# A change to a kernel

A Trainium2 kernel in raw Bass. Each change is traced through the code before it is run; then its result is given, and at the end why.

## The inputs

From the reference program:

~~~python
kernel_name = 'mk_conv_attn_hybrid_d2_conv_nchw384_bd3b13'
~~~

The reference program's inputs, by name, type and shape:

~~~text
x: float32 [8, 384, 32, 32]
L0_conv_norm_w: float32 [384]
L0_conv_in_proj_w: float32 [768, 384]
L0_conv_conv1d_w: float32 [384, 4]
L0_conv_conv1d_b: float32 [384]
L0_conv_x_proj_w: float32 [56, 384]
L0_conv_dt_proj_w: float32 [384, 24]
L0_conv_dt_proj_b: float32 [384]
L0_conv_A_log: float32 [384, 16]
L0_conv_D_param: float32 [384]
L0_conv_out_proj_w: float32 [384, 384]
L0_conv_scale_mod: float32 [1]
L0_conv_dw_w: float32 [384, 3, 3]
L0_conv_dw_b: float32 [384]
L0_conv_res_scale: float32 [1]
L1_attn_Wq: float32 [384, 384]
L1_attn_bq: float32 [384]
L1_attn_Wk: float32 [384, 384]
L1_attn_bk: float32 [384]
L1_attn_Wv: float32 [384, 384]
L1_attn_bv: float32 [384]
L1_attn_Wo: float32 [384, 384]
L1_attn_bo: float32 [384]
L1_ffn_c_fc_1: float32 [1536, 32]
L1_ffn_c_fc_2: float32 [1, 12]
L1_ffn_c_proj_1: float32 [32, 1536]
L1_ffn_c_proj_2: float32 [12, 1]
~~~

## The kernel

This version passes the check below. Parts that the changes do not touch are left out, as marked.

~~~python
from contextlib import ExitStack
import concourse.bass as bass
from concourse import mybir
F32 = mybir.dt.float32
BF16 = mybir.dt.bfloat16
ALU = mybir.AluOpType
ACT = mybir.ActivationFunctionType
AX = mybir.AxisListType.X
NB, C, HH, WW = 8, 384, 32, 32
L = HH * WW
KT = C // 128
HALF = L // 2
NS = 16
NTAP = 4
RANK = 24
NH, DH = 6, 64
QT = L // 128
FF = 1536
NF = FF // 128
KI = 32
WP = WW + 2
UP = L + 2 * (NTAP - 1)
ROWS = 2 * NS * KT
DROWS = NS * KT
VK = KT - 1
VROWS = 2 * NS * VK
(V_NW, V_CB, V_DTB, V_D, V_DWB, V_BQ, V_BK, V_BV, V_BO) = range(9)
V_CW, V_DW, V_A = 9, 13, 22
NV = V_A + NS
GROUPS = []
# ... lines 31 to 34 left out
NG = len(GROUPS)
NPJ = 20
FGRP = 3
NFG = NF // FGRP
ITEMS = (
    [("ln_mean", 0, 0.8), ("ln_var", 0, 0.9), ("ln_scale", 0, 0.9)]
    + [("proj", t, 0.75) for t in range(NPJ)]
    + [x for p in range(NG + 1) for x in (("scores", p, 0.9), ("values", p, 0.9))]
    + [("ctx_t", g, 0.4) for g in range(6)]
# ... lines 44 to 49 stand in the diff
    out, at = [[] for _ in range(ROWS)], 0.0
    for kind, n, w in ITEMS:
        out[min(ROWS - 1, int(at * ROWS / total))].append((kind, n))
# ... lines 53 to 58 stand in the diff
            return ctx.enter_context(nc.sbuf_tensor(name, shape, dt))
        def sem(name):
            return ctx.enter_context(nc.semaphore(name))
        vec = sb("vec", [128, KT, NV])
# ... lines 63 to 68 left out
        rs_col, g_col, eps6, eps5, bq_s = tiny[:, 0:1], tiny[:, 1:2], tiny[:, 2:3], tiny[:, 3:4], tiny[:, 4:7]
# ... lines 70 to 80 left out
        xres = sb("xres", [128, KT, L])
        delta = sb("delta", [128, KT, L])
        du_f = sb("du_f", [128, KT, L])
# ... lines 84 to 86 left out
        dA = [sb(f"dA{i}", [128, L]) for i in range(2)]
        hb = [sb(f"hb{i}", [128, L]) for i in range(3)]
        b_sb = sb("b_sb", [128, L])
        bc3 = [sb(f"bc3_{d}", [96, L], BF16) for d in range(2)]
        narrow = sb("narrow", [128, L])
# ... lines 92 to 97 stand in the diff
        area0 = sb("area0", [128, KT * HH * WP + KT * 2 * WP])
        area1 = sb("area1", [128, KT * UP])
        area2 = sb("area2", [128, KT * L])
        prob = sb("prob", [128, L])
        pt = sb("pt", [128, L])
        def tiled(area):
            return area[:, 0:KT * L].rearrange("p (k t) -> p k t", k=KT)
        ip_w = xn_area[:, 0:KT * 2 * C].rearrange("p (k e) -> p k e", k=KT)
# ... lines 106 to 111 stand in the diff
        sq_of = [tiled(area0), tiled(area2)]
        lnx_of = [xn1, xn2]
        qT, kT, ctxT = tiled(area0), tiled(area1), tiled(area0)
        vtok = area2[:, :].rearrange("p (j c) -> p j c", j=QT)
        ctxk = xn_area[:, :].rearrange("p (j c) -> p j c", j=QT)
        hid = area0[:, 0:2 * FGRP * HALF].rearrange("p (s f t) -> p s f t", s=2, f=FGRP)
        pB = ctx.enter_context(nc.psum_tensor("pB", [128, L], F32))
        pC = ctx.enter_context(nc.psum_tensor("pC", [128, L], F32))
        pW = ctx.enter_context(nc.psum_tensor("pW", [128, 4, HALF], F32))
# ... lines 121 to 132 stand in the diff
        b_ready, c_ready, bsb_ready, da_ready, m1_done, m1p_done, scan_done, m2_done, y_done = (
            sem(n) for n in ("b_ready", "c_ready", "bsb_ready", "da_ready", "m1_done", "m1p_done", "scan_done", "m2_done", "y_done"))
        yz_ready, op_ready, xa_ready = (sem(n) for n in ("yz_ready", "op_ready", "xa_ready"))
        ln_mean, ln_xc, ln_sq, ln_var, ln_log, ln_rs, ln_xn = (
            sem(n) for n in ("ln_mean", "ln_xc", "ln_sq", "ln_var", "ln_log", "ln_rs", "ln_xn"))
        pj_ready, pj_evac, s_ready, nmax_ready, p_ready, tr_ready, pt_ready, pv_done, rinv_ready, ctx_ready = (
            sem(n) for n in ("pj_ready", "pj_evac", "s_ready", "nmax_ready", "p_ready", "tr_ready", "pt_ready",
                             "pv_done", "rinv_ready", "ctx_ready"))
        ct_ready, ct_evac, wo_ready, wo_add = (sem(n) for n in ("ct_ready", "ct_evac", "wo_ready", "wo_add"))
        xr_ready, xr_evac, fc_ready, h_ready, r_done, r_evac, fo_ready, x2_ready = (
            sem(n) for n in ("xr_ready", "xr_evac", "fc_ready", "h_ready", "r_done", "r_evac", "fo_ready",
                             "x2_ready"))
        def at(per, b, n):
# ... lines 146 to 155 stand in the diff
            return ap if d == 0 else ap[:, ::-1]
# ... lines 157 to 167 stand in the diff
                             (prob[0:KI, 0:2 * C], k32[:, :]),
                             (small[0:12, 2:3], fc2[:, :]),
# ... lines 170 to 175 left out
                             (v_w[:, :, :], wv.rearrange("(k p) e -> p k e", p=128)),
                             (o_w[:, :, :], wo.rearrange("(k p) e -> p k e", p=128)),
# ... lines 178 to 196 stand in the diff
            pe.wait_ge(consts_in, NCONST)
            rep = prob[0:12, C:2 * C]
            for k in range(KT):
                pe.matmul(pW[:, 0, k:k + 1], rep[:, 128 * k:128 * k + 128], small[0:12, 2:3], start=True, stop=True)
            pe.matmul(pW[0:KI, 1, 0:C], small[0:12, 3:4].broadcast_to([12, KI]), rep, start=True, stop=True)
            pe.wait_ge(prep_pool, 1)
            pe.matmul(pW[:, 2, 0:2], small[0:1, 32:33].broadcast_to([1, 128]), small[0:1, 0:2],
                      start=True, stop=True).then_inc(prep_pe, 1)
            pe.wait_ge(prep_dve, 1)
            def project(bank, w, cols, src, toks, done):
# ... lines 207 to 212 stand in the diff
                mm.then_inc(done, 1)
            def step_sizes(b, d):
                for k in range(KT):
                    bank = (pB, pC)[k % 2]
# ... lines 217 to 239 left out
            def spread_c(b, d, n):
                if n:
                    pe.wait_ge(m2_done, at(ROWS, b, DROWS * d + KT * n))
                spread(b, d, n, pC, NS + n, c_ready)
            def item(kind, n, b):
                a = b - 1
                if kind == "ln_mean":
                    for c in range(2):
                        if n == 0:
                            pe.wait_ge(xa_ready, at(6, a, 6))
                            if isinstance(b, int):
                                pe.wait_ge(xd_evac, at(4, NB, 0))
                            else:
                                pe.wait_ge(xd_evac, at(4, b, 4))
                        else:
                            pe.wait_ge(wo_add, at(6, a, 6))
                        average(pW[:, 2 * c, :], xa, slice(c * HALF, (c + 1) * HALF), ln_mean)
                elif kind == "ln_var":
                    for c in range(2):
# ... lines 259 to 332 left out
                elif kind == "mlp":
# ... lines 334 to 349 left out
                    if q >= 1:
# ... lines 351 to 353 left out
                        for f in range(FGRP):
                            ft = FGRP * (q - 1) + f
                            mm = pe.matmul(pW[0:KI, 3, :], pr_w[:, ft, :], hid[:, (g - 1) % 2, f, :],
                                           start=(ft == 0), stop=(ft == NF - 1))
                        mm.then_inc(r_done, 1)
                elif kind == "mlp_out":
                    pe.wait_ge(r_evac, at(2, a, n + 1))
                    for m in range(KT):
# ... lines 362 to 389 stand in the diff
                        for c in range(2):
                            for k in range(KT):
                                mm = pe.matmul(pW[0:56, 2 * d + c, :], xp_w[:, k, :],
                                               uc[d][:, k, c * HALF:(c + 1) * HALF], start=(k == 0), stop=(k == KT - 1))
                        mm.then_inc(xd_ready, 1)
                if layer0:
                    for d in range(2):
# ... lines 397 to 420 stand in the diff
        def _(act):
            act.wait_ge(consts_in, NCONST)
            act.wait_ge(prep_pool, 3)
            act.activation(vec[:, :, V_A:V_A + NS], vec[:, :, V_A:V_A + NS], ACT.Exp).then_inc(prep_act, 1)
            act.copy(ident_bf[:, :], ident)
            act.copy(causal_bf[:, :], early[:, 0:128])
            act.copy(sel_bf[:, :], early[:, 128:160]).then_inc(prep_act, 1)
# ... lines 428 to 446 stand in the diff
                act.wait_ge(scan_done, at(ROWS, b, r - 1))
                if r % DROWS < KT:
# ... lines 449 to 457 stand in the diff
                if kind == "ln_var" and early:
                    for c in range(2):
                        if n == 0:
                            if isinstance(b, int):
                                act.wait_ge(du_ready, at(6, NB, 0))
                            else:
                                act.wait_ge(du_ready, at(6, b, 3))
                        act.wait_ge(ln_xc, at(4, a, 2 * n + c + 1))
                        toks = slice(c * HALF, (c + 1) * HALF)
                        act.activation(sq_of[n][:, :, toks], lnx_of[n][:, :, toks], ACT.Square).then_inc(ln_sq, 1)
                elif kind == "ln_scale" and early:
                    for c in range(2):
                        act.wait_ge(ln_var, at(4, a, 2 * n + c + 1))
                        act.activation(prob[:, c * HALF:(c + 1) * HALF], pW[:, 2 * c + 1, :], ACT.Ln,
                                       bias=eps5).then_inc(ln_log, 1)
# ... lines 473 to 521 left out
                elif kind == "mlp" and not early:
                    c, q = n // (NFG + 1), n % (NFG + 1)
                    g = c * NFG + q
                    if q < NFG:
                        act.wait_ge(fc_ready, at(2 * NFG, a, g + 1))
                        if g >= 2:
                            act.wait_ge(r_done, at(2 * NFG, a, g - 1))
                        act.activation(hid[:, g % 2, :, :], pW[:, 0:FGRP, :], ACT.Gelu).then_inc(h_ready, 1)
# ... lines 530 to 560 stand in the diff
                            act.activation(uc[d][:, k, :], uc[d][:, k, :], ACT.Silu,
# ... lines 562 to 568 stand in the diff
                            .then_inc(xd_evac, 1)
                    for d in range(2):
                        step_sizes(b, d)
# ... lines 572 to 587 stand in the diff
        @block.vector
        def _(dve):
            dve.memset(eps6, 1e-6)
# ... lines 591 to 604 left out
            def step_sizes(b, d):
                for k in range(KT):
# ... lines 607 to 611 left out
                    dve.wait_ge(sp_ready, at(6, b, 3 * d + k + 1))
                    dve.tensor_tensor(delta[:, k, :], delta[:, k, :], dA[k % 2][:, :], ALU.add)\
                       .then_inc(delta_ready, 1)
                for k in range(KT):
# ... lines 616 to 623 stand in the diff
                dve.wait_ge(y_done, at(ROWS, b, r - 2))
                if n == 0:
                    dve.wait_ge(du_ready, at(6, b, 3 * d + k + 1))
                    dve.wait_ge(split_step, at(10, b, 10))
                dve.tensor_tensor(hb[r % 3][:, :], du[d][:, k, :], pB[:, :], ALU.mult).then_inc(m1_done, 1)
# ... lines 629 to 637 left out
            def output_row(b, r, n, k, d):
                if k == 0:
                    dve.wait_ge(c_ready, at(2 * NS, b, NS * d + n + 1))
                dve.wait_ge(scan_done, at(ROWS, b, r + 1))
                dve.tensor_tensor(hb[r % 3][:, :], hb[r % 3][:, :], pC[:, :], ALU.mult).then_inc(m2_done, 1)
            def item(kind, n, b, early):
                a = b - 1
                if kind == "ln_mean" and not early:
                    for c in range(2):
                        toks = slice(c * HALF, (c + 1) * HALF)
                        if n == 0:
                            if isinstance(b, int):
                                dve.wait_ge(ip_ready, at(12, NB, 0))
                            else:
                                dve.wait_ge(ip_ready, at(12, b, 12))
                        dve.wait_ge(ln_mean, at(4, a, 2 * n + c + 1))
                        dve.tensor_tensor(lnx_of[n][:, :, toks], xa[:, :, toks],
                                          pW[:, 2 * c:2 * c + 1, :].broadcast_to([128, KT, HALF]),
                                          ALU.subtract).then_inc(ln_xc, 1)
                elif kind == "values" and early and n < NG:
                    dve.wait_ge(s_ready, at(NG, a, n + 1))
                    if n >= 2:
                        dve.wait_ge(p_ready, at(NG, a, n - 1))
                    for t, (h, i, c0) in enumerate(GROUPS[n]):
                        st = 2 * (n % 2) + t
                        mx = dve.tensor_reduce(stat[:, 0, st:st + 1], pS[:, c0:c0 + 128 * (i + 1)], AX, ALU.max,
                                               negate=True)
                    mx.then_inc(nmax_ready, 1)
                elif kind == "values" and not early and n:
                    g = n - 1
                    st, nt = 2 * (g % 2), len(GROUPS[g])
                    dve.wait_ge(p_ready, at(NG, a, g + 1))
                    dve.reciprocal(stat[:, 2, st:st + nt], stat[:, 1, st:st + nt]).then_inc(rinv_ready, 1)
                    dve.wait_ge(rinv_ready, at(NG, a, g + 1))
                    dve.wait_ge(pv_done, at(NG, a, g + 1))
                    for t, (h, i, c0) in enumerate(GROUPS[g]):
                        cx = dve.tensor_scalar(ctxk[:, i, DH * h:DH * h + DH], pW[:, 3, DH * t:DH * t + DH],
                                               stat[:, 2, st + t:st + t + 1], None, ALU.mult)
                    cx.then_inc(ctx_ready, 1)
                elif kind == "wo" and not early:
                    m, c = n // 2, n % 2
                    toks = slice(c * HALF, (c + 1) * HALF)
                    dve.wait_ge(wo_ready, at(6, a, n + 1))
                    dve.scalar_tensor_tensor(out=xa[:, m, toks], in0=pW[:, n % 4, :], scalar=vec[:, m, V_BO:V_BO + 1],
                                             in1=xa[:, m, toks], op0=ALU.add, op1=ALU.add).then_inc(wo_add, 1)
                elif kind == "mlp_out" and not early:
                    toks = slice(n * HALF, (n + 1) * HALF)
# ... lines 685 to 720 stand in the diff
                                step = 12 * d + KT * j + k
                                off = j if d == 0 else 2 * (NTAP - 1) - j
# ... lines 723 to 729 stand in the diff
                                else:
                                    dve.wait_ge(cv_step, at(24, b, step - 2))
                                    dve.scalar_tensor_tensor(out=uc[d][:, k, :], in0=src, scalar=w,
                                                             in1=uc[d][:, k, :], op0=ALU.mult, op1=ALU.add)\
# ... lines 734 to 740 stand in the diff
                    for d in range(2):
                        rest, parts = hb[d][0:32, :], bc3[d]
                        dve.wait_ge(xd_evac, at(4, b, 2 * d + 1))
                        dve.wait_ge(c_ready, at(2 * NS, b, 0))
# ... lines 745 to 752 left out
                    for d in range(2):
                        for k in range(KT):
# ... lines 755 to 761 stand in the diff
                                dve.wait_ge(yd_ready, at(6, b, k + 1))
                                dve.scalar_tensor_tensor(out=y[:, k, :], in0=uc[1][:, k, :], scalar=dcol,
                                                         in1=y[:, k, :], op0=ALU.mult, op1=ALU.add)\
                                   .then_inc(yd_ready, 1)
                    for d in range(2):
                        if d == 1:
                            dve.wait_ge(yd_ready, at(6, b, 6))
# ... lines 769 to 775 stand in the diff
                            if before:
# ... lines 777 to 800 stand in the diff
        @block.gpsimd
        def _(pool):
# ... lines 803 to 805 left out
            def item(kind, n, b):
                a = b - 1
                if kind == "ln_scale":
                    for c in range(2):
                        toks = slice(c * HALF, (c + 1) * HALF)
                        pool.wait_ge(ln_rs, at(4, a, 2 * n + c + 1))
# ... lines 812 to 825 stand in the diff
                                if n:
                                    pool.wait_ge(y_done, at(ROWS, b, r))
                                else:
                                    pool.wait_ge(du_ready, at(6, b, 3 * d + KT))
                                    pool.wait_ge(split_step, at(10, b, 10))
                                    pool.wait_ge(y_done, at(ROWS, b, r))
                                pool.wait_ge(bsb_ready, at(2 * NS, b, NS * d + n + 1))
                                pool.tensor_tensor(hb[last % 3][:, :], du[d][:, VK, :], b_sb[:, :], ALU.mult)\
                                    .then_inc(m1p_done, 1)
                            pool.wait_ge(m2_done, at(ROWS, b, r + 1))
                            if r < KT:
                                pool.wait_ge(yd_ready, at(6, b, 6))
                            else:
# ... lines 839 to 845 stand in the diff
    import numpy as np
# ... lines 847 to 863 left out
    at = {n[8:]: np.asarray(v) for n, v in inputs.items() if n.startswith("L1_attn_")}
# ... lines 865 to 893 left out
~~~

## The check

Each version is built for the chip and then run in the instruction-level simulator with its race detector on. The run must end, and the outputs must be finite and agree with the reference within bounds. A version can fail by a data race, a semaphore race, a deadlock, NaN or inf, wrong values, a read of memory that it has not written, or a refusal by the build. The simulator fills memory that was never written with NaN and refuses most reads of bytes that still belong to an earlier tile. The race detector takes semaphore waits and drains, with what follows from them, as order. Queue order serves between TensorE's matmuls and transposes, except in the row-tile case below; on another engine it does not order a compute instruction's write after an earlier compute instruction's read, whatever the distance. It also counts as data races, when nothing orders them, two engines on one PSUM bank and 32-partition quadrant, reads included; two matmuls from different row tiles of one tiling mode into one bank and quadrant; and two Pool instructions in which different Q7 cores both read or both write the same 16 partitions, the cores being counted from each operand's start partition. A wait on an engine's compute instruction covers its earlier compute instructions. Most reads of SBUF or PSUM bytes last written under another tensor's name are refused, padding included.

## Change 1, to the kernel above

~~~diff
--- before.py
+++ after.py
@@ -44,6 +44,7 @@
     + [("wo", t, 0.75) for t in range(6)]
     + [("ln_mean", 1, 0.8), ("ln_var", 1, 0.9), ("ln_scale", 1, 0.9), ("mlp_in", 0, 1.5)]
     + [x for c in range(2) for x in [("mlp", c * (NFG + 1) + q, 1.4) for q in range(NFG + 1)] + [("mlp_out", c, 1.0)]]
+    + [("next_square", 0, 0.8), ("next_mean", 0, 1.0), ("next_norm", 0, 1.0)]
 )
 def slots():
     total = sum(w for _, _, w in ITEMS)
@@ -53,6 +54,10 @@
         at += w
     return out
 SLOTS = slots()
+NEXT = ("next_square", "next_mean", "next_norm")
+ALONE = [(kind, n) for kind, n, _ in ITEMS if kind not in NEXT]
+def beside(r, layer1, more):
+    return [(kind, n) for kind, n in SLOTS[r] if more or kind not in NEXT] if layer1 else []
 def hybrid_block(nc, x, chan, scal, k128, k32, w_in, w_x, w_dt, w_out, wq, wk, wv, wo, fc1, fc2, pr1, pr2, out):
     with ExitStack() as ctx:
         def sb(name, shape, dt=F32):
@@ -92,6 +97,7 @@
         xr = narrow[0:KI, :]
         dtr = [narrow[32:32 + RANK, :], narrow[96:96 + RANK, :]]
         rr = narrow[64:64 + KI, :]
+        soft = [dA[0], dA[1], b_sb]
         early = du_f[:, 0, 0:256]
         xa = sb("xa", [128, KT, L])
         xn_area = sb("xn_area", [128, KT * L])
@@ -106,6 +112,8 @@
         xnp = area0[:, :].rearrange("p (k h w) -> p k h w", k=KT, h=HH + 2)
         up = area1[:, :].rearrange("p (k t) -> p k t", k=KT)
         uc_f = tiled(area2)
+        xnext, xsq, rstd = tiled(area2), tiled(area1), prob
+        gate = du_f
         uc = [uc_f, uc_b]
         du = [du_f, uc_b]
         xn1, xn2 = tiled(xn_area), tiled(area1)
@@ -121,12 +129,12 @@
         pS = pW[:, 0:2, :].rearrange("p b t -> p (b t)")
         consts_in, prep_act, prep_dve, prep_pe, prep_pool = (
             sem(n) for n in ("consts_in", "prep_act", "prep_dve", "prep_pe", "prep_pool"))
-        x_in, win_in, out_dma = (sem(n) for n in ("x_in", "win_in", "out_dma"))
+        x_in, xn_in, win_in, out_dma = (sem(n) for n in ("x_in", "xn_in", "win_in", "out_dma"))
         pad_zero, sq_ready, ms_ready, ms_log, rstd_ready, xn_ready, ip_ready, ip_evac = (
             sem(n) for n in ("pad_zero", "sq_ready", "ms_ready", "ms_log", "rstd_ready", "xn_ready", "ip_ready",
                              "ip_evac"))
-        dw_step, sig_ready, loc_ready, xres_ready, cv_step, uc_ready = (
-            sem(n) for n in ("dw_step", "sig_ready", "loc_ready", "xres_ready", "cv_step", "uc_ready"))
+        dw_step, dwt_ready, dwp_step, sig_ready, loc_ready, xres_ready, cv_step, uc_ready = (
+            sem(n) for n in ("dw_step", "dwt_ready", "dwp_step", "sig_ready", "loc_ready", "xres_ready", "cv_step", "uc_ready"))
         xd_ready, xd_evac, split_step, yd_ready = (sem(n) for n in ("xd_ready", "xd_evac", "split_step", "yd_ready"))
         dt_ready, relu_done, sp_abs, sp_exp, sp_ready, delta_ready, du_ready = (
             sem(n) for n in ("dt_ready", "relu_done", "sp_abs", "sp_exp", "sp_ready", "delta_ready", "du_ready"))
@@ -146,10 +154,11 @@
             v = b * per + n
             return max(v, 0) if isinstance(v, int) else v
         def samples(eng, iteration):
-            iteration(0, True, False)
-            with eng.Fori(1, NB) as b:
-                iteration(b, True, True)
-            iteration(NB, False, True)
+            iteration(0, True, False, True)
+            with eng.Fori(1, NB - 1) as b:
+                iteration(b, True, True, True)
+            iteration(NB - 1, True, True, False)
+            iteration(NB, False, True, False)
         def rows(d):
             return [(d * DROWS + n * KT + k, n, k) for n in range(NS) for k in range(KT)]
         def flow(d, ap):
@@ -157,11 +166,10 @@
         block = ctx.enter_context(nc.Block())
         @block.sync
         def _(sp):
-            def load_x(b):
-                sp.wait_ge(xa_ready, at(6, b, 0))
-                sp.dma_start(xres[:, :, :], x[b].rearrange("(k p) t -> p k t", p=128)).then_inc(x_in, 16)
+            def load_next(b):
+                sp.dma_start(xnext, x[b].rearrange("(k p) t -> p k t", p=128)).then_inc(xn_in, 16)
             sp.dma_start(ip_w, w_in.rearrange("(k p) e -> p k e", p=128)).then_inc(win_in, 16)
-            load_x(0)
+            load_next(0)
             for dst, src in ((vec[:, :, :], chan.rearrange("(k p) v -> p k v", p=128)),
                              (consts[:, :], k128[:, 0:256]), (early[:, :], k128[:, 256:512]),
                              (small[0:1, 0:2], scal[:, :]),
@@ -178,19 +186,27 @@
                              (fc_w, fc1[:, :]),
                              (pr_w[:, :, :], pr1.rearrange("(f p) i -> p f i", p=128))):
                 sp.dma_start(dst, src).then_inc(consts_in, 16)
-            def iteration(b, layer0, layer1):
-                if layer0 and not (isinstance(b, int) and b == 0):
-                    load_x(b)
+            def iteration(b, layer0, layer1, more):
+                if layer0:
+                    sp.wait_ge(xa_ready, at(6, b, 0))
+                    sp.dma_start(xres[:, :, :], x[b].rearrange("(k p) t -> p k t", p=128)).then_inc(x_in, 16)
                 if layer1:
-                    if layer0:
+                    if more:
                         sp.wait_ge(ct_evac, at(6, b, 0))
                         sp.dma_start(ip_w, w_in.rearrange("(k p) e -> p k e", p=128)).then_inc(win_in, 16)
+                        sp.wait_ge(ln_var, at(4, b, 0))
+                        load_next(b + 1)
                     sp.wait_ge(x2_ready, at(2, b, 0))
                     a = b - 1
                     sp.dma_start(out[a].rearrange("(k p) t -> p k t", p=128), xa[:, :, :]).then_inc(out_dma, 16)
+                elif more:
+                    sp.wait_ge(du_ready, at(6, b, 3))
+                    load_next(b + 1)
             samples(sp, iteration)
             sp.wait_ge(out_dma, 16 * NB)
-            sp.wait_ge(win_in, 16 * NB)
+            sp.wait_ge(win_in, 16 * (NB - 1))
+            sp.wait_ge(xn_in, 16 * NB)
+            sp.wait_ge(x_in, 16 * NB)
         NCONST = 17 * 16
         @block.tensor
         def _(pe):
@@ -207,6 +223,24 @@
                 for k in range(KT):
                     mm = pe.matmul(bank, w[:, k, cols], src[:, k, toks], start=(k == 0), stop=(k == KT - 1))
                 mm.then_inc(done, 1)
+            def in_project(b, part):
+                if part == 0:
+                    pe.wait_ge(xn_ready, at(3, b, 3))
+                    pe.wait_ge(rstd_ready, at(1, b, 1))
+                    pe.wait_ge(win_in, 16 if isinstance(b, int) else at(16, b, 0))
+                else:
+                    pe.wait_ge(xa_ready, at(6, b, 0))
+                for t in range(6 * part, 6 * part + 6):
+                    m, c = t // 2, t % 2
+                    if t % 6 >= 4:
+                        pe.wait_ge(ip_evac, at(12, b, t - 3))
+                    elif t >= 6:
+                        pe.wait_ge(ip_evac, at(12, b, 6))
+                    for k in range(KT):
+                        mm = pe.matmul(pW[:, t % 4, :], ip_w[:, k, 128 * m:128 * m + 128],
+                                       xnp[:, k, 1 + 16 * c:17 + 16 * c, 1:1 + WW],
+                                       start=(k == 0), stop=(k == KT - 1))
+                    mm.then_inc(ip_ready, 1)
             def average(bank, src, toks, done):
                 for k in range(KT):
                     mm = pe.matmul(bank, ones_c, src[:, k, toks], start=(k == 0), stop=(k == KT - 1))
@@ -362,28 +396,18 @@
                         mm = pe.matmul(pW[:, m, :], kout_w[:, 128 * m:128 * m + 128],
                                        rr[:, n * HALF:(n + 1) * HALF], start=True, stop=True)
                     mm.then_inc(fo_ready, 1)
-            def iteration(b, layer0, layer1):
+                elif kind == "next_mean":
+                    pe.wait_ge(x2_ready, at(2, b, 0))
+                    pe.wait_ge(xd_evac, at(4, b + 1, 0))
+                    pe.wait_ge(sq_ready, at(3, b + 1, 3))
+                    for c in range(2):
+                        average(pW[:, c, :], xsq, slice(c * HALF, (c + 1) * HALF), ms_ready)
+            def iteration(b, layer0, layer1, more):
                 if layer0:
-                    pe.wait_ge(m2_done, at(ROWS, b, 0))
-                    pe.wait_ge(sq_ready, at(3, b, 3))
-                    for c in range(2):
-                        average(pB[:, c * HALF:(c + 1) * HALF], uc_f,
-                                slice(c * HALF, (c + 1) * HALF), ms_ready)
-                    pe.wait_ge(xn_ready, at(3, b, 3))
-                    if isinstance(b, int):
-                        pe.wait_ge(win_in, 16)
-                    else:
-                        pe.wait_ge(win_in, at(16, b, 0))
-                    pe.wait_ge(xa_ready, at(6, b, 0))
-                    for t in range(12):
-                        m, c = t // 2, t % 2
-                        if t >= 4:
-                            pe.wait_ge(ip_evac, at(12, b, t - 3))
-                        for k in range(KT):
-                            mm = pe.matmul(pW[:, t % 4, :], ip_w[:, k, 128 * m:128 * m + 128],
-                                           xnp[:, k, 1 + 16 * c:17 + 16 * c, 1:1 + WW],
-                                           start=(k == 0), stop=(k == KT - 1))
-                        mm.then_inc(ip_ready, 1)
+                    if isinstance(b, int) and b == 0:
+                        item("next_mean", 0, -1)
+                        in_project(0, 0)
+                    in_project(b, 1)
                     pe.wait_ge(ip_evac, at(12, b, 12))
                     for d in range(2):
                         pe.wait_ge(uc_ready, at(6, b, 3 * d + 3))
@@ -397,24 +421,29 @@
                         step_sizes(b, d)
                         spread_b(b, d, 0)
                         for r, n, k in rows(d):
-                            if layer1:
-                                for kind, i in SLOTS[r]:
-                                    item(kind, i, b)
+                            for kind, i in beside(r, layer1, more):
+                                item(kind, i, b)
                             if k == 1 and n + 1 < NS:
                                 spread_b(b, d, n + 1)
                             if k == 0:
                                 spread_c(b, d, n)
+                    if more:
+                        if not layer1:
+                            item("next_mean", 0, b)
+                        in_project(b + 1, 0)
                     for t in range(6):
                         m, c = t // 2, t % 2
                         if t == 0:
                             pe.wait_ge(yz_ready, at(3, b, 3))
                             pe.wait_ge(x2_ready, at(2, b, 0))
+                            if more:
+                                pe.wait_ge(ip_evac, at(12, b + 1, 6))
                         if t >= 4:
                             pe.wait_ge(xa_ready, at(6, b, t - 3))
                         project(pW[:, t % 4, :], op_w, slice(128 * m, 128 * m + 128), y,
                                 slice(c * HALF, (c + 1) * HALF), op_ready)
                 else:
-                    for kind, i, _ in ITEMS:
+                    for kind, i in ALONE:
                         item(kind, i, b)
             samples(pe, iteration)
         @block.scalar
@@ -428,19 +457,20 @@
             act.wait_ge(prep_dve, 1)
             def step_sizes(b, d):
                 for k in range(KT):
-                    t = dA[k % 2]
-                    if k < 2:
+                    if k == 0:
                         act.wait_ge(scan_done, at(ROWS, b, DROWS * d))
-                        act.wait_ge(xn_ready, at(3, b, 3))
-                    else:
-                        act.wait_ge(delta_ready, at(6, b, 3 * d + 1))
+                        act.wait_ge(m1p_done, at(2 * NS, b, NS * d))
+                        if d == 0:
+                            act.wait_ge(delta_ready, at(6, b, 0))
                     act.wait_ge(dt_ready, at(6, b, 3 * d + k + 1))
-                    act.activation(t[:, :], (pB, pC)[k % 2][:, :], ACT.Abs,
+                    act.activation(soft[k][:, :], (pB, pC)[k % 2][:, :], ACT.Abs,
                                    bias=vec[:, k, V_DTB:V_DTB + 1]).then_inc(sp_abs, 1)
+                for k in range(KT):
                     act.wait_ge(sp_abs, at(6, b, 3 * d + k + 1))
-                    act.activation(t[:, :], t[:, :], ACT.Exp, scale=-1.0).then_inc(sp_exp, 1)
+                    act.activation(soft[k][:, :], soft[k][:, :], ACT.Exp, scale=-1.0).then_inc(sp_exp, 1)
+                for k in range(KT):
                     act.wait_ge(sp_exp, at(6, b, 3 * d + k + 1))
-                    act.activation(t[:, :], t[:, :], ACT.Ln, bias=1.0).then_inc(sp_ready, 1)
+                    act.activation(soft[k][:, :], soft[k][:, :], ACT.Ln, bias=1.0).then_inc(sp_ready, 1)
             def decay(b, r):
                 d, k = r // DROWS, r % KT
                 n = r % DROWS // KT
@@ -449,9 +479,32 @@
                     act.wait_ge(delta_ready, at(6, b, 3 * d + 3))
                 act.activation(dA[r % 2][:, :], delta[:, k, :], ACT.Exp,
                                scale=vec[:, k, V_A + n:V_A + n + 1]).then_inc(da_ready, 1)
+            def tap(b, j):
+                if j == 0:
+                    act.wait_ge(xn_ready, at(3, b, 3))
+                    act.wait_ge(m1p_done, at(2 * NS, b, 0))
+                    act.wait_ge(y_done, at(ROWS, b, 0))
+                if j > 2:
+                    act.wait_ge(dwp_step, at(8, b, j - 2))
+                win = xnp[:, VK, j // 3:j // 3 + HH, j % 3:j % 3 + WW]
+                dst = gate[:, VK, :] if j == 0 else hb[j % 2][:, :]
+                act.activation(dst.rearrange("p (h w) -> p h w", w=WW), win, ACT.Identity,
+                               bias=vec[:, VK, V_DWB:V_DWB + 1] if j == 0 else 0.0,
+                               scale=vec[:, VK, V_DW + j:V_DW + j + 1]).then_inc(dwt_ready, 1)
+            def copy_u(b):
+                for t in range(6):
+                    m, c = t // 2, t % 2
+                    act.wait_ge(ip_ready, at(12, b, t + 1))
+                    act.wait_ge(pad_zero, at(6, b, 6))
+                    act.copy(up[:, m, NTAP - 1 + c * HALF:NTAP - 1 + (c + 1) * HALF], pW[:, t % 4, :])\
+                        .then_inc(ip_evac, 1)
+                    if t >= 3:
+                        tap(b, t - 3)
             def copy_b(b, d, n):
                 act.wait_ge(b_ready, at(2 * NS, b, NS * d + n + 1))
                 act.wait_ge(m1p_done, at(2 * NS, b, NS * d + n))
+                if n == 0:
+                    act.wait_ge(delta_ready, at(6, b, 3 * d + 3))
                 act.copy(b_sb[:, :], pB[:, :]).then_inc(bsb_ready, 1)
             def item(kind, n, b, early):
                 a = b - 1
@@ -530,31 +583,36 @@
                     else:
                         act.wait_ge(r_done, at(2 * NFG, a, g))
                         act.copy(rr[:, c * HALF:(c + 1) * HALF], pW[0:KI, 3, :]).then_inc(r_evac, 1)
-            def iteration(b, layer0, layer1):
+                elif kind == "next_square" and early:
+                    act.wait_ge(xn_in, at(16, b + 1, 16))
+                    act.wait_ge(xr_ready, at(2, b, 0))
+                    act.wait_ge(cv_step, at(24, b + 1, 0))
+                    for k in range(KT):
+                        act.activation(xsq[:, k, :], xnext[:, k, :], ACT.Square).then_inc(sq_ready, 1)
+                elif kind == "next_mean" and not early:
+                    act.wait_ge(ms_ready, at(2, b + 1, 2))
+                    act.wait_ge(tr_ready, at(2 * NG, b, 0))
+                    act.activation(rstd[:, :], pS, ACT.Ln, bias=eps6).then_inc(ms_log, 1)
+                    act.wait_ge(ms_log, at(1, b + 1, 1))
+                    act.activation(rstd[:, :], rstd[:, :], ACT.Exp, scale=-0.5).then_inc(rstd_ready, 1)
+            def iteration(b, layer0, layer1, more):
                 if layer0:
-                    act.wait_ge(xa_ready, at(6, b, 0))
-                    for k in range(KT):
-                        act.wait_ge(x_in, at(16, b, 16))
-                        act.activation(uc_f[:, k, :], xres[:, k, :], ACT.Square).then_inc(sq_ready, 1)
-                    act.wait_ge(ms_ready, at(2, b, 2))
-                    act.wait_ge(scan_done, at(ROWS, b, 0))
-                    act.activation(dA[0][:, :], pB[:, :], ACT.Ln, bias=eps6).then_inc(ms_log, 1)
-                    act.wait_ge(ms_log, at(1, b, 1))
-                    act.activation(dA[0][:, :], dA[0][:, :], ACT.Exp, scale=-0.5).then_inc(rstd_ready, 1)
-                    for t in range(6):
-                        m, c = t // 2, t % 2
-                        act.wait_ge(ip_ready, at(12, b, t + 1))
-                        act.wait_ge(pad_zero, at(6, b, 6))
-                        act.copy(up[:, m, NTAP - 1 + c * HALF:NTAP - 1 + (c + 1) * HALF],
-                                 pW[:, t % 4, :]).then_inc(ip_evac, 1)
+                    if isinstance(b, int) and b == 0:
+                        item("next_square", 0, -1, True)
+                        item("next_mean", 0, -1, False)
+                        copy_u(0)
                     for t in range(6, 12):
                         m, c = t // 2 - 3, t % 2
                         act.wait_ge(ip_ready, at(12, b, t + 1))
                         act.wait_ge(yz_ready, at(3, b, 0))
                         act.activation(zs[:, m, c * HALF:(c + 1) * HALF], pW[:, t % 4, :], ACT.Silu).then_inc(ip_evac, 1)
+                        tap(b, t - 3)
                     for k in range(KT):
-                        act.wait_ge(dw_step, at(27, b, 24 + k + 1))
-                        act.activation(y[:, k, :], y[:, k, :], ACT.Sigmoid).then_inc(sig_ready, 1)
+                        if k < VK:
+                            act.wait_ge(dw_step, at(9 * VK, b, 8 * VK + k + 1))
+                        else:
+                            act.wait_ge(dwp_step, at(8, b, 8))
+                        act.activation(gate[:, k, :], gate[:, k, :], ACT.Sigmoid).then_inc(sig_ready, 1)
                     for d in range(2):
                         for k in range(KT):
                             act.wait_ge(cv_step, at(24, b, 12 * d + 9 + k + 1))
@@ -562,7 +620,7 @@
                                            bias=vec[:, k, V_CB:V_CB + 1]).then_inc(uc_ready, 1)
                     for d in range(2):
                         act.wait_ge(xd_ready, at(2, b, d + 1))
-                        act.wait_ge(y_done, at(ROWS, b, 0))
+                        act.wait_ge(dwp_step, at(8, b, 8))
                         act.copy(hb[d][0:32, :], pW[0:32, 2 * d:2 * d + 2, :].rearrange("p b t -> p (b t)"))\
                             .then_inc(xd_evac, 1)
                         act.copy(dtr[d], pW[32:56, 2 * d:2 * d + 2, :].rearrange("p b t -> p (b t)"))\
@@ -572,16 +630,21 @@
                         copy_b(b, d, 0)
                         decay(b, DROWS * d)
                         for r, n, k in rows(d):
-                            for kind, i in SLOTS[r] if layer1 else ():
+                            for kind, i in beside(r, layer1, more):
                                 item(kind, i, b, True)
                             if r + 1 < DROWS * (d + 1):
                                 decay(b, r + 1)
                             if k == 2 and n + 1 < NS:
                                 copy_b(b, d, n + 1)
-                            for kind, i in SLOTS[r] if layer1 else ():
+                            for kind, i in beside(r, layer1, more):
                                 item(kind, i, b, False)
+                    if more:
+                        if not layer1:
+                            item("next_square", 0, b, True)
+                            item("next_mean", 0, b, False)
+                        copy_u(b + 1)
                 else:
-                    for kind, i, _ in ITEMS:
+                    for kind, i in ALONE:
                         item(kind, i, b, True)
                         item(kind, i, b, False)
             samples(act, iteration)
@@ -616,8 +679,35 @@
                     dve.wait_ge(delta_ready, at(6, b, 3 * d + k + 1))
                     dve.wait_ge(m1_done, at(VROWS, b, VK * NS * d))
                     dve.wait_ge(m1p_done, at(2 * NS, b, NS * d))
+                    if d == 0:
+                        dve.wait_ge(xres_ready, at(3, b, 3))
                     dve.tensor_tensor(du[d][:, k, :], delta[:, k, :], uc[d][:, k, :], ALU.mult)\
                        .then_inc(du_ready, 1)
+            def depthwise(b, part):
+                for j in ((0, 1, 2), (3, 4, 5, 6, 7, 8))[part]:
+                    for k in range(VK):
+                        step = VK * j + k
+                        win = xnp[:, k, j // 3:j // 3 + HH, j % 3:j % 3 + WW]
+                        acc = gate[:, k, :].rearrange("p (h w) -> p h w", w=WW)
+                        w = vec[:, k, V_DW + j:V_DW + j + 1]
+                        if j == 0:
+                            dve.wait_ge(xn_ready, at(3, b, k + 1))
+                            dve.tensor_scalar(acc, win, w, vec[:, k, V_DWB:V_DWB + 1], ALU.mult, ALU.add)\
+                               .then_inc(dw_step, 1)
+                        else:
+                            dve.wait_ge(dw_step, at(9 * VK, b, step - VK + 1))
+                            dve.scalar_tensor_tensor(out=acc, in0=win, scalar=w, in1=acc, op0=ALU.mult,
+                                                     op1=ALU.add).then_inc(dw_step, 1)
+            def finish(b):
+                for t in range(6):
+                    m, c = t // 2, t % 2
+                    toks = slice(c * HALF, (c + 1) * HALF)
+                    dve.wait_ge(op_ready, at(6, b, t + 1))
+                    dve.wait_ge(xres_ready, at(3, b, 3))
+                    dve.wait_ge(out_dma, at(16, b, 0))
+                    dve.scalar_tensor_tensor(out=xa[:, m, toks], in0=pW[:, t % 4, :], scalar=g_col,
+                                             in1=xres[:, m, toks], op0=ALU.mult, op1=ALU.add)\
+                       .then_inc(xa_ready, 1)
             def input_row(b, r, n, k, d):
                 if k == 0:
                     dve.wait_ge(bsb_ready, at(2 * NS, b, NS * d + n + 1))
@@ -685,36 +775,28 @@
                     dve.wait_ge(fo_ready, at(2, a, n + 1))
                     dve.wait_ge(wo_add, at(6, a, 6))
                     dve.tensor_tensor(xa[:, :, toks], xa[:, :, toks], pW[:, 0:3, :], ALU.add).then_inc(x2_ready, 1)
-            def iteration(b, layer0, layer1):
-                if layer0:
-                    dve.wait_ge(xa_ready, at(6, b, 0))
+                elif kind == "next_norm" and early:
+                    dve.wait_ge(r_done, at(2 * NFG, b, 0))
+                    dve.wait_ge(ms_ready, at(2, b + 1, 2))
                     for border in (xnp[:, :, 0, :], xnp[:, :, HH + 1, :], xnp[:, :, 1:1 + HH, 0:1],
                                    xnp[:, :, 1:1 + HH, WW + 1:WP], up[:, :, 0:NTAP - 1], up[:, :, UP - NTAP + 1:UP]):
                         dve.memset(border, 0.0).then_inc(pad_zero, 1)
-                    dve.wait_ge(x_in, at(16, b, 16))
-                    dve.wait_ge(pad_zero, at(6, b, 6))
+                    dve.wait_ge(rstd_ready, at(1, b + 1, 1))
+                    dve.wait_ge(loc_ready, at(3, b + 1, 0))
                     for k in range(KT):
-                        dve.wait_ge(rstd_ready, at(1, b, 1))
                         dve.scalar_tensor_tensor(out=xnp[:, k, 1:1 + HH, 1:1 + WW],
-                                                 in0=xres[:, k, :].rearrange("p (h w) -> p h w", w=WW),
+                                                 in0=xnext[:, k, :].rearrange("p (h w) -> p h w", w=WW),
                                                  scalar=vec[:, k, V_NW:V_NW + 1],
-                                                 in1=dA[0][:, :].rearrange("p (h w) -> p h w", w=WW),
+                                                 in1=rstd[:, :].rearrange("p (h w) -> p h w", w=WW),
                                                  op0=ALU.mult, op1=ALU.mult).then_inc(xn_ready, 1)
-                    dve.wait_ge(op_ready, at(6, b, 0))
-                    for j in range(9):
-                        for k in range(KT):
-                            step = KT * j + k
-                            win = xnp[:, k, j // 3:j // 3 + HH, j % 3:j % 3 + WW]
-                            acc = y[:, k, :].rearrange("p (h w) -> p h w", w=WW)
-                            w = vec[:, k, V_DW + j:V_DW + j + 1]
-                            if j == 0:
-                                dve.wait_ge(xn_ready, at(3, b, k + 1))
-                                dve.tensor_scalar(acc, win, w, vec[:, k, V_DWB:V_DWB + 1], ALU.mult, ALU.add)\
-                                   .then_inc(dw_step, 1)
-                            else:
-                                dve.wait_ge(dw_step, at(27, b, step - 2))
-                                dve.scalar_tensor_tensor(out=acc, in0=win, scalar=w, in1=acc, op0=ALU.mult,
-                                                         op1=ALU.add).then_inc(dw_step, 1)
+            def iteration(b, layer0, layer1, more):
+                if layer0:
+                    if isinstance(b, int) and b == 0:
+                        item("next_norm", 0, -1, True)
+                    depthwise(b, 0)
+                    if not (isinstance(b, int) and b == 0):
+                        finish(b - 1)
+                    depthwise(b, 1)
                     for d in range(2):
                         for j in range(NTAP):
                             for k in range(KT):
@@ -723,7 +805,7 @@
                                 src, w = up[:, k, off:off + L], vec[:, k, V_CW + j:V_CW + j + 1]
                                 if j == 0:
                                     dve.wait_ge(ip_evac, at(12, b, 2 * k + 2))
-                                    dve.wait_ge(ms_ready, at(2, b, 2))
+                                    dve.wait_ge(xn_ready, at(3, b, 3))
                                     dve.wait_ge(m1_done, at(VROWS, b, 0))
                                     dve.wait_ge(m1p_done, at(2 * NS, b, 0))
                                     dve.tensor_scalar(uc[d][:, k, :], src, w, None, ALU.mult).then_inc(cv_step, 1)
@@ -734,7 +816,7 @@
                                        .then_inc(cv_step, 1)
                     for k in range(KT):
                         dve.wait_ge(sig_ready, at(3, b, k + 1))
-                        acc = y[:, k, :].rearrange("p (h w) -> p h w", w=WW)
+                        acc = gate[:, k, :].rearrange("p (h w) -> p h w", w=WW)
                         dve.scalar_tensor_tensor(out=acc, in0=acc, scalar=rs_col, in1=xnp[:, k, 1:1 + HH, 1:1 + WW],
                                                  op0=ALU.mult, op1=ALU.mult).then_inc(loc_ready, 1)
                     low = hb[2][0:32, 0:HALF].bitcast(BF16)
@@ -755,7 +837,7 @@
                             dve.wait_ge(uc_ready, at(6, b, 3 * d + k + 1))
                             dcol = vec[:, k, V_D:V_D + 1]
                             if d == 0:
-                                dve.wait_ge(xres_ready, at(3, b, k + 1))
+                                dve.wait_ge(op_ready, at(6, b, 0))
                                 dve.tensor_scalar(y[:, k, :], uc[0][:, k, :], dcol, None, ALU.mult)\
                                    .then_inc(yd_ready, 1)
                             else:
@@ -769,7 +851,7 @@
                         step_sizes(b, d)
                         before = None
                         for r, n, k in rows(d):
-                            for kind, i in SLOTS[r] if layer1 else ():
+                            for kind, i in beside(r, layer1, more):
                                 item(kind, i, b, True)
                             if k < VK:
                                 input_row(b, r, n, k, d)
@@ -777,24 +859,19 @@
                                 output_row(b, *before)
                             scan_row(b, r, n, k, d)
                             before = (r, n, k, d)
-                            for kind, i in SLOTS[r] if layer1 else ():
+                            for kind, i in beside(r, layer1, more):
                                 item(kind, i, b, False)
                         output_row(b, *before)
+                    if more and not layer1:
+                        item("next_norm", 0, b, True)
                     for k in range(KT):
                         dve.wait_ge(y_done, at(ROWS, b, ROWS))
                         dve.wait_ge(ip_evac, at(12, b, 12))
                         dve.tensor_tensor(y[:, k, :], y[:, k, :], zs[:, k, :], ALU.mult).then_inc(yz_ready, 1)
-                    for t in range(6):
-                        m, c = t // 2, t % 2
-                        toks = slice(c * HALF, (c + 1) * HALF)
-                        dve.wait_ge(op_ready, at(6, b, t + 1))
-                        dve.wait_ge(xres_ready, at(3, b, 3))
-                        dve.wait_ge(out_dma, at(16, b, 0))
-                        dve.scalar_tensor_tensor(out=xa[:, m, toks], in0=pW[:, t % 4, :], scalar=g_col,
-                                                 in1=xres[:, m, toks], op0=ALU.mult, op1=ALU.add)\
-                           .then_inc(xa_ready, 1)
+                    if not more:
+                        finish(b)
                 else:
-                    for kind, i, _ in ITEMS:
+                    for kind, i in ALONE:
                         item(kind, i, b, True)
                         item(kind, i, b, False)
             samples(dve, iteration)
@@ -812,14 +889,20 @@
                         pool.tensor_tensor(lnx_of[n][:, :, toks], lnx_of[n][:, :, toks],
                                            prob[:, c * HALF:(c + 1) * HALF].unsqueeze(1).broadcast_to([128, KT, HALF]),
                                            ALU.mult).then_inc(ln_xn, 1)
-            def iteration(b, layer0, layer1):
+            def iteration(b, layer0, layer1, more):
                 if layer0:
+                    for j in range(1, 9):
+                        pool.wait_ge(dwt_ready, at(9, b, j + 1))
+                        pool.wait_ge(dwp_step, at(8, b, j - 1))
+                        pool.tensor_tensor(gate[:, VK, :], gate[:, VK, :], hb[j % 2][:, :], ALU.add)\
+                            .then_inc(dwp_step, 1)
                     for k in range(KT):
                         pool.wait_ge(loc_ready, at(3, b, k + 1))
-                        pool.tensor_tensor(xres[:, k, :], xres[:, k, :], y[:, k, :], ALU.add).then_inc(xres_ready, 1)
+                        pool.wait_ge(x_in, at(16, b, 16))
+                        pool.tensor_tensor(xres[:, k, :], xres[:, k, :], gate[:, k, :], ALU.add).then_inc(xres_ready, 1)
                     for d in range(2):
                         for r, n, k in rows(d):
-                            for kind, i in SLOTS[r] if layer1 else ():
+                            for kind, i in beside(r, layer1, more):
                                 item(kind, i, b)
                             if k == 0:
                                 last = r + VK
@@ -839,7 +922,7 @@
                                 pool.wait_ge(y_done, at(ROWS, b, r - 2))
                             pool.tensor_tensor(y[:, k, :], y[:, k, :], hb[r % 3][:, :], ALU.add).then_inc(y_done, 1)
                 else:
-                    for kind, i, _ in ITEMS:
+                    for kind, i in ALONE:
                         item(kind, i, b)
             samples(pool, iteration)
 def constants():
~~~

### Trace

1. Hunks in order.
 - `ITEMS` gains three `next_*` items. `NEXT`, `ALONE` and `beside` filter them.
 - Views: `soft` = dA[0], dA[1], b_sb. `xnext` is on area2, `xsq` on area1, `rstd` is `prob`, and `gate` is du_f.
 - Semaphores `xn_in`, `dwt_ready` and `dwp_step` are new.
 - `samples` peels the last layer-0 sample: 0, Fori 1..NB-2, NB-1, NB, with a flag `more`.
 - Sync: `load_next` prefetches x into area2; xres is loaded separately under `x_in`.
 - PE: `in_project` is split into two parts; `next_mean` averages into pW banks 0 and 1.
 - ACT: `step_sizes` is batched by function; `tap` and `copy_u` are added, and `next_square`/`next_mean` take over the norm.
 - DVE: `depthwise` covers two of three channel tiles, `finish` moves, and `next_norm` writes borders and xnp.
 - Pool: adds the third tile's taps into gate and uses gate for xres.

2. The `samples` hunk changes what `b` is. Before: `iteration(0, True, False)`, a Fori over 1..7 with a loop value, then `iteration(NB, False, True)`. After: 0 (int), Fori over 1..6 (value), then `iteration(NB - 1, True, True, False)` with int 7, then int 8. Lines that test `isinstance(b, int)` could formerly assume that an int reaching a layer-1 item meant b = 8 with no layer 0 beside it. With int 7 that assumption is gone. Each printed test needs a number.

3. PE `ln_mean`, n = 0: `pe.wait_ge(xd_evac, at(4, NB, 0))` gives 32. The other branch at b = 7 would give 4*7+4 = 32. They are equal, and sample 7's evacuations precede the rows on ACT. Closed.

4. DVE `ln_mean`, n = 0: `dve.wait_ge(ip_ready, at(12, NB, 0))` gives 96. The other branch gives 12*7+12 = 96. `in_project(7, 1)` makes the last six before the rows. Closed.

5. ACT `ln_var`, n = 0: `act.wait_ge(du_ready, at(6, NB, 0))` gives 48. The other branch, `at(6, b, 3)`, would give 45 at b = 7. These differ by the three increments of direction 1. Can ACT get 48 at the place where it waits?
 - Placement: `ITEMS` starts with `("ln_mean", 0, 0.8), ("ln_var", 0, 0.9)`, so `ln_var` 0 starts at weight 0.8. The projections alone add 15 to the total, the MLP 16 and the rest more. The slot is `int(0.8 * 96 / total)` with a total above 47, hence row 0 or 1, well inside direction 0 (rows 0 to 47).
 - `beside(r, layer1, more)` with layer1 true and more false drops only `NEXT` kinds, so `ln_var` remains and runs beside that row.

6. Who raises `du_ready` to 48? DVE's `step_sizes(b, d)` does `.then_inc(du_ready, 1)` three times per direction. After samples 0..6 the count is 42. Direction 0 of sample 7 brings 45. Direction 1 brings 46 to 48, but each of those follows `dve.wait_ge(delta_ready, at(6, b, 3 * d + k + 1))`, that is 46, 47, 48. The delta add that makes those follows `dve.wait_ge(sp_ready, at(6, b, 3 * d + k + 1))`, again 46 to 48. `sp_ready` is incremented by ACT's own `step_sizes(b, 1)`, which stands in the program after all rows of d = 0. ACT is parked on the `ln_var` wait in row 0 or 1 of d = 0, and the Trainium skill gives ScalarE's queue as strict FIFO, so its later Ln instructions cannot pass the wait. ACT waits for DVE, which waits for ACT. No schedule escapes.

7. Is the test perhaps altered by the diff? The diff has no hunk over that `ln_var` block; the printed text `if isinstance(b, int): act.wait_ge(du_ready, at(6, NB, 0))` stands. The iteration call passes `NB - 1`, a Python int from `NB, C, HH, WW = 8, ...`, and `item(kind, i, b, True)` hands it on unchanged. The Fori body never meets this branch. At b = 8 the wait of 48 would be right, but b = 7 comes first. The finding holds.

8. Does something earlier fail first?
 - Weight load: for `in_project(1, 0)` the int branch asks 16 and the first load gives it. For b+1 = 2 it asks 32: first load plus the load of iteration 1. Six loop loads plus one give 7*16, matching `win_in, 16 * (NB - 1)`. `xn_in`: one initial, one in iteration 0, six in the loop, hence 8*16. `x_in`: eight. Closed.

9. area2 reuse. Iteration 0: `load_next(1)` waits `du_ready` 3, when direction 0 has finished reading uc_f; the yd reads precede it on DVE and du's semaphore covers earlier DVE instructions. In the loop it waits `ln_var` at 4b, which is all four of sample a = b-1; the values matmuls that read vtok precede the last two of them on PE. Closed.

10. `rstd` on prob: for sample 0 the `rep` constants staged in prob are read by PE before its `ms_ready` increment, which ACT waits for. In the loop prob's last readers are ordered through `tr_ready` at 2·NG·b and the later MLP chain that `next_mean` follows on PE. Closed on the printed lines.

11. `gate` on du_f: the staged `early[:, 0:160]` is read by ACT copies before ACT's `rstd_ready`, which precedes `xn_ready` and the first depthwise write. Sample b's gate is overwritten by du only after `xres_ready` 3b+3, printed in `step_sizes`. Earlier du_f reads by Pool are covered for ACT by `m1p_done`, and on DVE the final y multiply's wait on all `y_done` precedes. Closed.

12. hb taps: tap j writes hb[j % 2]; for j = 3 it waits `dwp_step` 8b+1, which is Pool's read of j = 1. Pool's adds chain on `dwp_step`. ACT's xd copy into hb waits `dwp_step` 8b+8. Closed.

13. pW banks across samples: part 0 leaves banks 2, 3, 0, 1 for t = 2..5, copied under `ip_evac`; the out projection waits `ip_evac` 12(b+1)+6. Part 1's t = 6 waits `xa_ready` 6b and `ip_evac` 12b+6, so all banks are free. Closed.

14. Weighing: the samples before 7 show no printed fault, though some layer-1 lines are left out. In iteration 7 the hang of steps 5 and 6 is certain: ACT asks for 48 while the count can reach only 45. The forecast is a deadlock in the peeled last layer-0 iteration.

Verdict before the run: it deadlocks (chance of passing: 3 in 100).

### Result

The version deadlocked.

~~~text
DeadlockException: Deadlock detected!
simulate(): machine quiescent with 40 timeline(s) still parked — deadlock:
  core 0 I-10728: parked on SemWait { wait: SyncWait { sync_type: semaphore, id: 137, ant_name: Some("c_ready"), wait_mode: sem_ge_imm, wait_value: Some(225), wait_reg: None }, receive_overhead_ns: 11 }
  core 0 I-115: parked on SemWait { wait: SyncWait { sync_type: semaphore, id: 176, ant_name: Some("x2_ready"), wait_mode: sem_ge_imm, wait_value: Some(14), wait_reg: None }, receive_overhead_ns: 0 }
  core 0 I-13250: parked on SemWait { wait: SyncWait { sync_type: semaphore, id: 143, ant_name: Some("m2_done"), wait_mode: sem_ge_imm, wait_value: Some(673), wait_reg: None }, receive_overhead_ns: 8 }
  core 0 I-2300: parked on SemWait { wait: SyncWait { sync_type: semaphore, id: 150, ant_name: Some("ln_sq"), wait_mode: sem_ge_imm, wait_value: Some(25), wait_reg: None }, receive_overhead_ns: 29 }
[cut]
~~~

## Trying a fix

Step 5 found it: ACT's du_ready wait of 48. Tensor's ln_sq 25 is at(4, 6, 1), which that parked ACT owes; DVE's c_ready 225, Pool's m2_done 673 and Sync's x2_ready 14 follow in sample 7. Only b == NB may ask 48.

~~~diff
--- before.py
+++ after.py
@@ -512,5 +512,5 @@
                     for c in range(2):
                         if n == 0:
-                            if isinstance(b, int):
+                            if isinstance(b, int) and b == NB:
                                 act.wait_ge(du_ready, at(6, NB, 0))
                             else:
~~~

Sample 7 now waits for du_ready 45, which direction 0 supplies before the rows, as in the loop; iteration 8 still waits for 48. The other two printed integer branches give equal values, 32 and 96, so they stay. The same 45-type order held for samples 1 to 6. The risk is a left-out integer test, or a race in the peeled tail that the hang hid. Chance of passing: 80 in 100.

The patched version passed the check.

The pass confirms that asking for 45 at b = 7 and 48 at b = 8 removes the hang; the patched version was not run on a chip. The patch cures the fault and gives up no overlap. `ln_sq` 25 as Tensor's rests on left-out `ln_var` lines, and the printed part of the message does not show ACT's `du_ready` wait; that wait is read from the code and borne out by the patch. "The other two printed integer branches" is false: `16 if isinstance(b, int) else at(16, b, 0)` is a third, reached only with samples 0 and 1 as integers.

## Why change 1 failed

A wait is satisfiable only if its missing increments do not depend on work behind it in the waiting engine's own queue. In the kernel before the change, sample 7 was a loop value and took the other branch; the integer case was b = 8, when all increments existed. A chip would hang too: the cycle follows from the code's own waits, and the Trainium skill's page on debugging hangs names unsatisfiable semaphore waits as a cause (not run).

The trace in hindsight. The forecast of a deadlock was right, and steps 5 and 6 decided it. Step 5 allowed "row 0 or 1"; the parked `c_ready` 225 points to row 0, since PE's items there precede `spread_c`. Steps 9 and 10 lean partly on left-out `ln_var`, `values` and MLP lines. Step 12's "tap j writes hb[j % 2]" is false for j = 0, whose `dst` is `gate[:, VK, :]`; it holds from j = 1 on, and the outcome does not turn on it. The patched version, which differs only in the one test, supports the closures of steps 8 to 13. Steps 3 and 4 hold: both branches give 32 and 96 at b = 7.

To carry over. When a loop's last trip is peeled into a call with a Python integer, evaluate every unchanged `isinstance(b, int)` branch at that integer, and check that each awaited count can be reached from that point in the waiting engine's own program.
